# A change to a kernel

A Trainium2 kernel in raw Bass. Each change is traced through the code before it is run; then its result is given, and at the end why.

## The inputs

From the reference program:

~~~python
kernel_name = 'mk_conv_preact_d2_conv_nchw512_r4_75d9f8'
~~~

The reference program's inputs, by name, type and shape:

~~~text
x: float32 [32, 128, 28, 28]
L0_conv_weight: float32 [128, 128, 3, 3]
L0_conv_bias: float32 [128]
L0_conv_mask_weight: float32 [128]
L0_conv_filter: float32 [128, 1]
L1_conv_ln_w: float32 [128]
L1_conv_ln_b: float32 [128]
L1_conv_q_w: float32 [128, 128]
L1_conv_k_w: float32 [128, 128]
L1_conv_v_w: float32 [128, 128]
L1_conv_o_w: float32 [128, 128]
L1_conv_W1: float32 [8, 16, 16]
L1_conv_b1: float32 [8, 1, 16]
L1_conv_ttt_ln_w: float32 [8, 16]
L1_conv_ttt_ln_b: float32 [8, 16]
L1_conv_lr_w: float32 [8, 1, 128]
L1_conv_lr_b: float32 [8, 1, 1]
L1_conv_tok_idx_delta: float32 [16]
L1_conv_post_w: float32 [128]
L1_conv_post_b: float32 [128]
~~~

## The kernel

This version passes the check below. Parts that the changes do not touch are left out, as marked.

~~~python
from contextlib import ExitStack
import numpy as np
import concourse.bass as bass
from concourse import mybir
ALU = mybir.AluOpType
ACT = mybir.ActivationFunctionType
AX = mybir.AxisListType
F32 = mybir.dt.float32
F16 = mybir.dt.float16
B, C, H, W = 32, 128, 28, 28
HW = H * W
PH, PW = H + 2, W + 2
GN_CH = 4
NH, HD, CS = 8, 16, 16
GB = 8
NG = B // GB
# ... lines 17 to 35 left out
class Steps:
    def __init__(self, sem, names):
        self.sem, self.names = sem, names.split()
    def count(self, name, turn):
        return turn * len(self.names) + self.names.index(name) + 1
class Step:
    def __init__(self, sem):
        self.sem = sem
    def count(self, turn):
        return turn + 1
class Landed:
    def __init__(self, sems, transfers=1):
        self.sems, self.each = sems, 16 * transfers
    def sem(self, turn):
        return self.sems[turn % len(self.sems)]
    def count(self, turn):
        return (turn // len(self.sems) + 1) * self.each
# ... lines 53 to 55 left out
    def cut(self, shape, dt=F32):
# ... lines 57 to 69 left out
def program(nc, x, convw, vecs, wqkvl, wo, rows, w1b1, gmat, ramp, ident, causal, blk, invtok, rope, out):
    ctx = ExitStack()
    with ctx:
# ... lines 73 to 123 left out
        mbd = second.cut([NG, NH, GB, CS, 2], F16)
        ktqt1 = second.cut([2, NG, NH, GB, CS, 2], F16)
        ktqt0 = second.cut([2, NG, NH, GB, CS, 2], F16)
# ... lines 127 to 130 left out
        blocks = kqk[:, :].rearrange("p (o g h b d a) -> p o g h b d a", o=3, g=NG, h=NH, b=GB, a=2)
# ... lines 132 to 171 left out
        hl16 = scan.cut([2, 2, NG, C, 2], F16)
# ... lines 173 to 178 left out
        kqt16 = scan.cut([2, NG, NH, CS, 2], F16)
        mc16 = scan.cut([NG * C, 2], F16)
# ... lines 181 to 199 left out
        s_group = [sem(f"x_group_{q}_loaded") for q in range(NG)]
# ... lines 201 to 212 left out
        s_x2 = [sem(f"x2_group_{q}_stored") for q in range(NG)]
        s_xs = [sem(f"xs_buffer_{k}_stored") for k in range(2)]
        s_xs_early = sem("xs_first_half_landed")
        bn1 = steps("image_stats", "half0 half1 image aggr")
# ... lines 217 to 227 left out
        ev_v = steps("conv_added", "half0 half1 bn0 bn1 image aggr")
# ... lines 229 to 245 left out
        rope_sin_done = step("rope_sin")
        rope_sum_done = step("rope_sum")
        qk_high_done = step("qk_high")
        qk_low_done = step("qk_low")
        q_out_done = step("q_out")
        k_scaled_done = step("k_scaled")
        target_done = step("target")
        fold_k_done = step("fold_k")
        fold_q_done = step("fold_q")
        kt_copy_done = step("kt_copy")
        qt_copy_done = step("qt_copy")
        k_dot_q_done = step("k_dot_q")
        m_mask_done = step("m_mask")
        m_high_done = step("m_high")
        m_low_done = step("m_low")
        z_done = step("z")
        z_square_done = step("z_square")
        z_sum_done = step("z_sum")
        z_root_done = step("z_root")
        z_inverse_done = step("z_inverse")
        z_hat_done = step("z_hat")
        z_rate_done = step("z_rate")
        g_scaled_done = step("g_scaled")
        g_hat_done = step("g_hat")
        g_dot_done = step("g_dot")
        g_means_done = step("g_means")
        g_along_done = step("g_along")
        g_centre_done = step("g_centre")
        g_both_done = step("g_both")
        g_rated_done = step("g_rated")
        g_high_done = step("g_high")
        g_low_done = step("g_low")
        b_step_done = step("b_step")
        b_high_done = step("b_high")
        b_low_done = step("b_low")
        grad_done = step("grad")
        w_step_done = step("w_step")
        w_high_done = step("w_high")
        w_low_done = step("w_low")
        o_done = step("o")
        o_square_done = step("o_square")
        o_sum_done = step("o_sum")
        o_root_done = step("o_root")
        o_inverse_done = step("o_inverse")
        o_hat_done = step("o_hat")
        o_scaled_done = step("o_scaled")
        o_sum_q_done = step("o_sum_q")
        post_stats_done = step("post_stats")
        post_aggr_done = step("post_aggr")
        post_root_done = step("post_root")
        post_inverse_done = step("post_inverse")
        post_norm_done = step("post_norm")
        post_turn_done = step("post_turn")
        post_copy_done = step("post_copy")
        out_project_done = step("out_project")
        final_done = step("final")
        block = ctx.enter_context(nc.Block())
        N_CONST = 6
        N_PREP = 23
        N_FOLDED = 11
        def image_of(b):
            return xres[:, b % RING, :]
        def heads(ap):
            return ap.rearrange("p (h d) -> p h d", d=HD)
        def over_dims(ap):
            n = ap.shape[1]
            return ap.rearrange("p (h o) -> p h o", o=1).to_broadcast([128, n, HD])
        def over_pair(ap):
            return ap.rearrange("p (o c) -> p o c", o=1).to_broadcast([128, GP, C])
        def pair(ap):
            return ap.rearrange("p (g c) -> p g c", g=GP)
        def guard(f):
            return lambda s, *k: f(s, *k) if 0 <= s < NS else None
# ... lines 319 to 328 stand in the diff
                sp.dma_start(dst, src).then_inc(s_first, 16)
            for k in range(GB // 2):
                sp.dma_start(xres[:, 2 * k:2 * k + 2, :], x[2 * k:2 * k + 2].rearrange("b c n -> c b n")).then_inc(s_pair[0][k], 16)
            sp.dma_start(convw_s.rearrange("c t o -> c (t o)"), convw).then_inc(s_convw, 16)
            sp.wait_ge(s_first, 48)
            for dst, src in ((row[:, :], rows), (wo_s[:, :], wo), (wqkvl_s, wqkvl), (ident_s[:, :], ident),
                             (blk_s, blk), (causal_s, causal), (invtok_s, invtok),
                             (rope_s[:, :, :, :].rearrange("p a n d -> p (a n d)"), rope),
                             (w1b1_s.rearrange("p a c -> p (a c)"), w1b1)):
                sp.dma_start(dst, src).then_inc(s_tables, 16)
            for q in (1, 2):
                sp.dma_start(xres[:, q * GB:(q + 1) * GB, :], x[q * GB:(q + 1) * GB].rearrange("b c n -> c b n")).then_inc(s_group[q], 16)
            def x2_store(q):
                sp.wait_ge(ev_v.sem, ev_v.count("half1", GB * q + GB - 1))
                at = (GB * q) % RING
                if q == NG - 1:
                    sp.dma_start(x2_t.rearrange("b c n -> c b n"), xres[:, at:at + GB, :]).then_inc(s_x2[q], 16)
                else:
                    for k in range(GB):
                        sp.dma_start(x2_d[:, :, GB * q + k, :].rearrange("n c t -> c n t"),
                                     xres[:, at + k, :].rearrange("c (n t) -> c n t", t=CS)).then_inc(s_x2[q], 16)
            def xs_store(b):
                sp.wait_ge(xs_p.sem, xs_p.count(b))
                part = xs16[:, b % 2, :, :].rearrange("c n a -> c (n a)")
                if b >= FRONT:
                    sp.dma_start(xs_t[b - FRONT], part).then_inc(s_xs[b % 2], 16)
                else:
                    sp.dma_start(xs_d[:, :, b, :].rearrange("n c e -> c n e"),
                                 part.rearrange("c (n e) -> c n e", e=2 * CS)).then_inc(s_xs[b % 2], 16)
            for b in range(B):
                if b % GB == 0 and b > 0:
                    x2_store(b // GB - 1)
                for i in scaled_at(b):
                    xs_store(i)
                    if i < GB and i % 2 == 1:
                        if i == 1:
                            sp.wait_ge(s_x2[0], 16 * GB)
                        sp.wait_ge(xs_a.sem, xs_a.count("whole", i))
                        k = i // 2
                        sp.dma_start(xres[:, 2 * k:2 * k + 2, :], x[24 + 2 * k:26 + 2 * k].rearrange("b c n -> c b n")).then_inc(s_pair[1][k], 16)
            def xs_load(c, first, last):
                if last <= FRONT:
                    return sp.dma_start(xs_in[:, c % 2, first:last, :, :].rearrange("c b t a -> c (b t a)"),
                                        xs_d[c, :, first:last, :].rearrange("c b e -> c (b e)"))
                return sp.dma_start(xs_in[:, c % 2, first:last, :, :].rearrange("c b t a -> c b (t a)"),
                                    xs_t[:, :, 2 * CS * c:2 * CS * (c + 1)].rearrange("b c e -> c b e"))
            for k in range(2):
                sp.wait_ge(s_xs[k], 16 * (B // 4))
            sp.wait_ge(cv_t.sem, cv_t.count("half1", B - 1))
            xs_load(0, 0, B // 2).then_inc(s_xs_early, 16)
            x2_store(NG - 1)
            for b in range(B - GB, B):
                xs_store(b)
            for k in range(2):
                sp.wait_ge(s_xs[k], 16 * (B // 2))
            xs_load(0, B // 2, FRONT).then_inc(xs_landed.sem(0), 16)
            xs_load(0, FRONT, B).then_inc(xs_landed.sem(0), 16)
            @guard_chunk
            def xs_next(c):
                if c == 0:
                    return
                if c >= 2:
                    sp.wait_ge(rate_project_done.sem, rate_project_done.count(c - 2))
                    sp.wait_ge(project_done.sem, project_done.count(2 * (c - 2) + 1))
                xs_load(c, 0, FRONT).then_inc(xs_landed.sem(c), 16)
                xs_load(c, FRONT, B).then_inc(xs_landed.sem(c), 16)
            @guard_chunk
            def kq_spread(c):
                sp.wait_ge(qk_low_done.sem, qk_low_done.count(2 * c + 1))
                sp.wait_ge(qk_high_done.sem, qk_high_done.count(2 * c + 1))
                if c == 0:
                    sp.wait_ge(s_kq_zero, 1)
                if c >= 1:
# ... lines 402 to 437 left out
            def turn(k):
# ... lines 439 to 442 left out
            for k in range(NCH + 4):
                turn(k)
# ... lines 445 to 447 left out
        def _(pool):
# ... lines 449 to 565 left out
            def turn(k):
# ... lines 567 to 578 left out
                rope_sin(2 * k)
                o_scaled(2 * k - 6)
                o_sum_q(2 * k - 6)
                rope_sum(2 * k)
                b_low(2 * k - 5)
                w_low(2 * k - 5)
                g_scaled(2 * k - 4)
                g_hat(2 * k - 4)
                g_dot(2 * k - 4)
                k_scaled(2 * k)
                target(2 * k)
                q_out(2 * k)
                g_both(2 * k - 4)
                g_scaled(2 * k - 3)
            for k in range(NCH + 4):
                turn(k)
        @block.scalar
        def _(act):
            act.wait_ge(s_const, N_CONST)
            def gn_root(i, first, n):
                act.wait_ge(gn_p.sem, gn_p.count("var", i))
                act.activation(gstd[:, first:first + n], p_gn[:, B:B + n], ACT.Sqrt, bias=eps_s[:, 0:1]).then_inc(gn_s.sem, 1)
            def normalise(b):
                if b >= 4:
                    act.wait_ge(cv_k.sem, cv_k.count(b - 4))
                act.activation(gx[:, b % 4, :], image_of(b), ACT.Identity, bias=gshift[:, b:b + 1],
                               scale=gscale[:, b:b + 1], accum_out=tot[:, b % 4:b % 4 + 1]).then_inc(cv_g.sem, 1)
            def add_bias(b):
                act.wait_ge(cv_g.sem, cv_g.count("gx", b))
                act.activation(image_of(b), image_of(b), ACT.Identity, bias=vec[:, V_BIAS:V_BIAS + 1]).then_inc(cv_g.sem, 1)
            def mask_parts(b):
                p = b % 2
                act.wait_ge(cv_v.sem, cv_v.count("dist", b))
                flat = ab[:, p, :, :].rearrange("c a i -> c (a i)")
                act.activation(flat, flat, ACT.Abs).then_inc(cv_m.sem, 1)
                act.wait_ge(cv_m.sem, cv_m.count("absd", b))
                act.activation(ab[:, p, 0, :], ab[:, p, 0, :], ACT.Identity, bias=eps_s[:, 4:5], scale=mwn[:, 0:1]).then_inc(cv_m.sem, 1)
                act.activation(ab[:, p, 1, :], ab[:, p, 1, :], ACT.Copy, scale=mwn[:, 0:1]).then_inc(cv_m.sem, 1)
            def relu(b):
                act.wait_ge(cv_k.sem, cv_k.count(b))
                act.activation(xm[:, b % 2, :], xm[:, b % 2, :], ACT.Relu).then_inc(cv_s.sem, 1)
                act.wait_ge(cv_s.sem, cv_s.count("relu", b))
                if b >= 2:
                    act.wait_ge(cv_t.sem, cv_t.count("half1", b - 2))
                act.activation(pad[:, b % 2, 0, 1:H + 1, 1:W + 1], xm[:, b % 2, :].rearrange("p (i j) -> p i j", j=W),
                               ACT.Copy).then_inc(cv_s.sem, 1)
            def scaled(b):
                act.wait_ge(gn_v.sem, gn_v.count("shift", 8 if b >= 3 * GB else 2 * (b // GB) + 3))
                if b >= 2:
                    act.wait_ge(xs_p.sem, xs_p.count(b - 2))
                act.activation(xs32[:, b % 2, :], image_of(b), ACT.Identity, bias=gshift[:, b:b + 1],
                               scale=gscale[:, b:b + 1]).then_inc(xs_a.sem, 1)
                act.wait_ge(xs_a.sem, xs_a.count("whole", b))
                if b >= 2:
                    act.wait_ge(s_xs[b % 2], 16 * (b // 2))
                act.activation(xs16[:, b % 2, :, 0], xs32[:, b % 2, :], ACT.Copy).then_inc(xs_a.sem, 1)
            gn_root(0, 0, 2)
            act.wait_ge(gn_v.sem, gn_v.count("shift", 0))
            normalise(0)
            normalise(1)
            act.wait_ge(s_convw, 16)
            act.activation(convw16[:, 0, :, :], convw_s, ACT.Copy, scale=CONV_SCALE).then_inc(cw.sem, 1)
            mask_parts(0)
            add_bias(0)
            mask_parts(1)
            relu(0)
            add_bias(1)
            relu(1)
            gn_root(1, 2, GB - 2)
            act.wait_ge(gn_v.sem, gn_v.count("shift", 1))
            normalise(2)
            add_bias(2)
# ... lines 651 to 665 stand in the diff
                    mask_parts(b + 3)
                for k in scaled_at(b):
                    scaled(k)
            gn_root(8, GB * (NG - 1), GB)
            for b in range(B - GB, B):
                scaled(b)
            act.wait_ge(s_prep, N_PREP)
            @guard
            def x_square(s):
                act.wait_ge(project_done.sem, project_done.count(s))
                if s >= 2:
                    act.wait_ge(ln_root_done.sem, ln_root_done.count(s - 2))
                for k in range(GP):
                    last = act.activation(p_j[k][:, 3 * C:4 * C], p_j[k][:, 3 * C:4 * C], ACT.Square, accum_out=lssq[:, s % 2, k:k + 1])
                last.then_inc(x_square_done.sem, 1)
            @guard
            def ln_root(s):
                act.wait_ge(x_square_done.sem, x_square_done.count(s))
                if s >= 2:
                    act.wait_ge(ln_inverse_done.sem, ln_inverse_done.count(s - 2))
                act.activation(lstd[:, s % 2, :], lssq[:, s % 2, :], ACT.Sqrt, bias=eps_s[:, 3:4],
                               scale=W_SCALE * W_SCALE / C).then_inc(ln_root_done.sem, 1)
            @guard
            def qk_high(s):
                c, g = s // 2, GP * (s % 2)
                act.wait_ge(rope_sum_done.sem, rope_sum_done.count(s))
                if c >= 2:
                    act.wait_ge(kq_landed.sem(c - 2), kq_landed.count(c - 2))
                for o in range(2):
                    at = o if c % 2 == 1 else 1 - o
                    last = act.activation(hl16[:, c % 2, at, g:g + GP, :, 0], pair(qk[:, o, :]), ACT.Copy)
                last.then_inc(qk_high_done.sem, 1)
            @guard_chunk
            def rate_gate(c):
                act.wait_ge(rate_scaled_done.sem, rate_scaled_done.count(c))
                if c >= 3:
                    act.wait_ge(z_rate_done.sem, z_rate_done.count(2 * (c - 3) + 1))
                act.activation(gate[:, c % 3, :, :, :].rearrange("p a g h -> p (a g h)"),
                               lgt[:, c % 3, :, :, :].rearrange("p a g h -> p (a g h)"), ACT.Sigmoid).then_inc(rate_gate_done.sem, 1)
            def turned_copy(s, o):
                g = GP * (s % 2)
                return act.activation(kqt16[:, o, g:g + GP, :, :, :].rearrange("p g h t a -> p g a (h t)"),
                                      p_kt[:, :].rearrange("p (g a n) -> p g a n", g=GP, a=2), ACT.Copy)
            @guard
            def kt_copy(s):
                c = s // 2
                act.wait_ge(fold_k_done.sem, fold_k_done.count(s))
                if c >= 1:
                    act.wait_ge(turned_landed.sem(c - 1), turned_landed.count(c - 1))
                turned_copy(s, 1).then_inc(kt_copy_done.sem, 1)
            @guard
            def qt_copy(s):
                c = s // 2
                act.wait_ge(fold_q_done.sem, fold_q_done.count(s))
                if c >= 1:
                    act.wait_ge(turned_landed.sem(c - 1), turned_landed.count(c - 1))
                    act.wait_ge(k_dot_q_done.sem, k_dot_q_done.count(c - 1))
                turned_copy(s, 0).then_inc(qt_copy_done.sem, 1)
            @guard_chunk
            def m_high(c):
                act.wait_ge(m_mask_done.sem, m_mask_done.count(c))
                if c >= 1:
                    act.wait_ge(m_landed.sem(c - 1), m_landed.count(c - 1))
                act.activation(mc16[:, :, 0], p_m[:, :], ACT.Copy).then_inc(m_high_done.sem, 1)
            @guard
            def z_square(s):
                act.wait_ge(z_done.sem, z_done.count(s))
                if s >= 1:
                    act.wait_ge(z_sum_done.sem, z_sum_done.count(s - 1))
                act.activation(sq, p_x[s % 2][:, 0:SC], ACT.Square).then_inc(z_square_done.sem, 1)
            @guard
            def z_root(s):
# ... lines 738 to 799 left out
            def xr_load(c):
                if c == 0:
                    for q in range(NG):
                        act.wait_ge(s_x2[q], 16 if q == NG - 1 else 16 * GB)
# ... lines 804 to 808 left out
            def turn(k):
# ... lines 810 to 843 left out
            for k in range(NCH + 5):
                turn(k)
        @block.vector
        def _(dve):
# ... lines 848 to 855 left out
            def gn_centre(i, first, n):
                cols = slice(first, first + n)
                dve.wait_ge(gn_p.sem, gn_p.count("mean", i))
                dve.tensor_tensor(mean_off[:, cols], mv[:, cols, 0], p_gn[:, 0:n], ALU.subtract).then_inc(gn_v.sem, 1)
                dve.wait_ge(gn_v.sem, gn_v.count("off", i))
                dve.tensor_tensor(cmb[:, cols], mean_off[:, cols], mean_off[:, cols], ALU.mult).then_inc(gn_v.sem, 1)
                dve.wait_ge(gn_v.sem, gn_v.count("sq", i))
                dve.tensor_tensor(cmb[:, cols], cmb[:, cols], mv[:, cols, 1], ALU.add).then_inc(gn_v.sem, 1)
            def gn_scale(i, first, n):
                cols = slice(first, first + n)
                dve.wait_ge(gn_s.sem, gn_s.count(i))
                dve.reciprocal(gscale[:, cols], gstd[:, cols]).then_inc(gn_v.sem, 1)
                dve.wait_ge(gn_v.sem, gn_v.count("scale", i))
                dve.scalar_tensor_tensor(out=gshift[:, cols], in0=p_gn[:, 0:n], scalar=-1.0, in1=gscale[:, cols],
                                         op0=ALU.mult, op1=ALU.mult).then_inc(gn_v.sem, 1)
# ... lines 871 to 923 left out
            def add_conv(b, h):
# ... lines 925 to 927 left out
                dve.scalar_tensor_tensor(out=part, in0=p_conv[b % 2][h][:, 0:HALF], scalar=1.0 / CONV_SCALE, in1=part,
                                         op0=ALU.mult, op1=ALU.add).then_inc(ev_v.sem, 1)
            @when_image
            def sum_half(b, h):
                dve.wait_ge(ev_v.sem, ev_v.count(f"half{h}", b))
                dve.bn_stats(bn[:, 1, h, :], image_of(b)[:, h * HALF:(h + 1) * HALF]).then_inc(ev_v.sem, 1)
            @when_image
            def sum_image(b):
                dve.wait_ge(ev_v.sem, ev_v.count("bn1", b))
                dve.bn_aggr(mv1[:, 1, :], bn[:, 1, :, :].rearrange("c h k -> c (h k)")).then_inc(ev_v.sem, 1)
            @when_image
            def sum_kept(b):
                dve.wait_ge(ev_v.sem, ev_v.count("image", b))
                dve.tensor_copy(mv[:, b, :], mv1[:, 1, :]).then_inc(ev_v.sem, 1)
# ... lines 942 to 948 left out
            def stats_first(b):
                if b % 2 == 0:
                    dve.wait_ge(s_pair[0][b // 2], 16)
                if b >= 1:
                    dve.wait_ge(bn1.sem, bn1.count("aggr", b - 1))
# ... lines 954 to 967 left out
            gn_centre(0, 0, 2)
            gn_scale(0, 0, 2)
# ... lines 970 to 982 left out
            gn_centre(1, 2, GB - 2)
            gn_scale(1, 2, GB - 2)
# ... lines 985 to 997 left out
            prepared(dve.tensor_tensor(g2[:, :], row[:, R_G:R_G + C], row[:, R_G:R_G + C], ALU.mult))
            w1f = w1b1_s.rearrange("p a c -> p (a c)")
            prepared(dve.tensor_reduce(wmean, heads(w1f), AX.X, ALU.add))
            prepared(dve.tensor_scalar(wmean, wmean, 1.0 / HD, None, ALU.mult))
            prepared(dve.tensor_tensor(heads(w1f), heads(w1f), over_dims(wmean), ALU.subtract))
            for k, (state, scale) in enumerate(((wst, STATE_SCALE), (bst, STATE_SCALE / CS))):
                start = w1b1_s[:, k, :].rearrange("p (o c) -> p o c", o=1).to_broadcast([128, NG, C])
                prepared(dve.tensor_scalar(state[:, :, :].rearrange("p k (g c) -> p (k g) c", c=C), start, scale, None, ALU.mult))
            for state, halves in ((wst, w16), (bst, b16)):
                prepared(dve.tensor_copy(halves[:, :, 0, 0, :], state[:, :, :]))
                prepared(dve.tensor_tensor(halves[:, :, 0, 1, :], state[:, :, :], halves[:, :, 0, 0, :], ALU.subtract))
            prepared(dve.tensor_copy(wg, wqkvl_s))
            prepared(dve.tensor_tensor(wg[:, 2 * C:3 * C], wqkvl_s[:, 2 * C:3 * C], row[:, R_G:R_G + C], ALU.mult))
            prepared(dve.tensor_scalar(wc, wg, vec[:, V_LNW:V_LNW + 1], None, ALU.mult))
            prepared(dve.tensor_scalar(ln_rep, ident_s[:, :], 0.0, vec[:, V_LNB:V_LNB + 1], ALU.mult, ALU.add))
            prepared(dve.tensor_scalar(mean_m, ident_s[:, :], 0.0, 1.0 / C, ALU.mult, ALU.add))
            prepared(dve.tensor_scalar(wa16[:, 3 * C:4 * C], ident_s[:, :], -1.0 / C, None, ALU.add))
            prepared(dve.tensor_scalar(wo_p[:, :], wo_s[:, :], vec[:, V_PW:V_PW + 1], None, ALU.mult))
            assert done[0] == N_PREP, done[0]
            def fold_weights():
                n = [0]
                def folded(ins):
                    n[0] += 1
                    ins.then_inc(s_folded, 1)
                    dve.wait_ge(s_folded, n[0])
                dve.wait_ge(s_fold, 4)
                folded(dve.tensor_tensor(ln_rep, row[:, R_G:R_G + C], row[:, R_B:R_B + C], ALU.mult))
                folded(dve.tensor_copy(bias[:, 0:2 * C], p_y[:, 0:2 * C]))
                folded(dve.tensor_tensor(bias[:, 2 * C:3 * C], p_y[:, 2 * C:3 * C], ln_rep, ALU.subtract))
                folded(dve.tensor_tensor(bias[:, 3 * C:PROJ], p_y[:, 3 * C:PROJ], row[:, R_LRB:R_LRB + NH], ALU.add))
                folded(dve.tensor_tensor(whi, wc, p_x[0][:, 0:PROJ], ALU.subtract))
                folded(dve.tensor_scalar(wa16[:, 0:3 * C], whi[:, 0:3 * C], W_SCALE, None, ALU.mult))
                folded(dve.scalar_tensor_tensor(out=wb16[:, :], in0=whi[:, 0:3 * C], scalar=W_SCALE, in1=wa16[:, 0:3 * C],
                                                op0=ALU.mult, op1=ALU.subtract))
                folded(dve.tensor_scalar(wl16[:, 0, :], whi[:, 3 * C:PROJ], W_SCALE, None, ALU.mult))
                folded(dve.scalar_tensor_tensor(out=wl16[:, 1, :], in0=whi[:, 3 * C:PROJ], scalar=W_SCALE, in1=wl16[:, 0, :],
                                                op0=ALU.mult, op1=ALU.subtract))
                folded(dve.tensor_copy(out_bias[:, :], p_x[1][:, 0:1]))
                folded(dve.tensor_tensor(wo_p[:, :], wo_p[:, :], p_x[1][:, SC:SC + C], ALU.subtract))
                assert n[0] == N_FOLDED
            def image(b):
                i, q = b % GB, b // GB
                n, m, e = b + 2, b + 3, b - 1
                turn = i == 4 and q < NG - 1
                second_turn = i == 1 and q > 0
                ahead = i < 4 and q < NG - 1
                c, d = GB * (q + 1) + 2 * i, GB * (q + 1) + 2 * i + 1
                if ahead and q + 1 < NG - 1:
                    dve.wait_ge(s_group[q + 1], 16)
                if ahead and q + 1 == NG - 1:
                    dve.wait_ge(s_pair[1][i], 16)
                masked(n)
                mask_rows(m)
                if ahead:
                    dve.wait_ge(bn1.sem, bn1.count("aggr", c - 1))
                    stats_half(c, 0)
                mask_cols(m)
                mask_floor(m)
                sum_half(e, 0)
                mask_inverse(m)
                if ahead:
                    stats_half(c, 1)
                mask_ratio(m)
                sum_half(e, 1)
                mask_magic(m)
                if ahead:
                    stats_image(c)
                mask_dist(m)
                sum_image(e)
                if ahead:
                    stats_kept(c)
                sum_kept(e)
                if ahead:
# ... lines 1071 to 1090 stand in the diff
                    fold_weights()
            sum_half(B - 1, 0)
            sum_half(B - 1, 1)
            sum_image(B - 1)
            sum_kept(B - 1)
            dve.wait_ge(ev_v.sem, ev_v.count("aggr", B - 1))
            gn_centre(8, GB * (NG - 1), GB)
            gn_scale(8, GB * (NG - 1), GB)
            def zero_late():
                dve.wait_ge(xs_a.sem, xs_a.count("whole", B - 1))
                dve.wait_ge(s_x2[0], 16 * GB)
                dve.wait_ge(s_x2[1], 16 * GB)
                dve.wait_ge(s_x2[3], 16)
                dve.memset(ktqt1.rearrange("p o g h b t a -> p (o g h b t a)"), 0.0).then_inc(s_kt_zero[1], 1)
                dve.memset(mbd.rearrange("p g h b t a -> p (g h b t a)"), 0.0).then_inc(s_m_zero, 1)
            @guard
            def ln_inverse(s):
                dve.wait_ge(ln_root_done.sem, ln_root_done.count(s))
                if s >= 2:
                    dve.wait_ge(norm_done.sem, norm_done.count(s - 2))
                    dve.wait_ge(rate_scaled_done.sem, rate_scaled_done.count(s // 2 - 1))
                dve.reciprocal(lrstd[:, s % 2, :], lstd[:, s % 2, :]).then_inc(ln_inverse_done.sem, 1)
            @guard
            def norm(s):
                dve.wait_ge(ln_inverse_done.sem, ln_inverse_done.count(s))
                if s >= 1:
                    dve.wait_ge(rope_cos_done.sem, rope_cos_done.count(s - 1))
                    dve.wait_ge(rope_sin_done.sem, rope_sin_done.count(s - 1))
                    dve.wait_ge(target_done.sem, target_done.count(s - 1))
                for k in range(GP):
                    last = dve.scalar_tensor_tensor(out=nrm[:, :, k * C:(k + 1) * C], in0=p_j[k][:, 0:3 * C].rearrange("p (o c) -> p o c", c=C),
                                                    scalar=lrstd[:, s % 2, k:k + 1],
                                                    in1=bias[:, 0:3 * C].rearrange("p (o c) -> p o c", c=C), op0=ALU.mult, op1=ALU.add)
                last.then_inc(norm_done.sem, 1)
            @guard_chunk
            def rate_scaled(c):
                dve.wait_ge(rate_project_done.sem, rate_project_done.count(c))
                dve.wait_ge(ln_inverse_done.sem, ln_inverse_done.count(GP * c + 1))
                if c >= 3:
                    dve.wait_ge(rate_gate_done.sem, rate_gate_done.count(c - 3))
                for g in range(NG):
                    last = dve.scalar_tensor_tensor(out=lgt[:, c % 3, g // GP, g % GP, :], in0=p_m[:, g * NH:(g + 1) * NH],
                                                    scalar=lrstd[:, g // GP, g % GP:g % GP + 1], in1=bias[:, 3 * C:PROJ],
                                                    op0=ALU.mult, op1=ALU.add)
                last.then_inc(rate_scaled_done.sem, 1)
            @guard
            def rope_cos(s):
                n = s // 2
                dve.wait_ge(norm_done.sem, norm_done.count(s))
                if s >= 1:
                    dve.wait_ge(rope_sum_done.sem, rope_sum_done.count(s - 1))
                table = rope_s[:, 0, n, :].rearrange("p (o d) -> p o d", o=1).to_broadcast([128, 2 * GP * NH, HD])
                dve.tensor_tensor(heads(ra.rearrange("p o c -> p (o c)")), heads(nrm[:, 0:2, :].rearrange("p o c -> p (o c)")), table,
                                  ALU.mult).then_inc(rope_cos_done.sem, 1)
            @guard
            def qk_low(s):
                c, g = s // 2, GP * (s % 2)
                dve.wait_ge(qk_high_done.sem, qk_high_done.count(s))
                for o in range(2):
                    at = o if c % 2 == 1 else 1 - o
                    last = dve.tensor_tensor(hl16[:, c % 2, at, g:g + GP, :, 1], pair(qk[:, o, :]),
                                             hl16[:, c % 2, at, g:g + GP, :, 0], ALU.subtract)
                last.then_inc(qk_low_done.sem, 1)
            @guard_chunk
            def m_mask(c):
                dve.wait_ge(k_dot_q_done.sem, k_dot_q_done.count(c))
                dve.scalar_tensor_tensor(out=heads(p_m[:, :]), in0=heads(p_m[:, :]), scalar=1.0,
                                         in1=cmask[:, :].rearrange("p (o c) -> p o c", o=1).to_broadcast([128, NG * NH, CS]),
                                         op0=ALU.add, op1=ALU.mult).then_inc(m_mask_done.sem, 1)
            @guard_chunk
            def m_low(c):
                dve.wait_ge(m_high_done.sem, m_high_done.count(c))
                dve.tensor_tensor(mc16[:, :, 1], p_m[:, :], mc16[:, :, 0],
# ... lines 1164 to 1286 left out
            def turn(k):
# ... lines 1288 to 1301 left out
                z_hat(2 * k - 4)
                m_mask(k - 2)
                qk_low(2 * k)
                post_aggr(2 * k - 6)
                m_low(k - 2)
                z_rate(2 * k - 4)
                g_means(2 * k - 4)
                g_along(2 * k - 4)
                g_centre(2 * k - 4)
                o_sum(2 * k - 5)
                post_inverse(2 * k - 6)
                z_sum(2 * k - 3)
                o_inverse(2 * k - 5)
                g_rated(2 * k - 4)
                z_inverse(2 * k - 3)
                ln_inverse(2 * k + 1)
                z_hat(2 * k - 3)
                norm(2 * k + 1)
                g_low(2 * k - 4)
                rope_cos(2 * k + 1)
                o_hat(2 * k - 5)
                g_means(2 * k - 3)
                g_centre(2 * k - 3)
                g_along(2 * k - 3)
                b_step(2 * k - 4)
                z_rate(2 * k - 3)
                w_step(2 * k - 4)
                g_rated(2 * k - 3)
                rate_scaled(k)
                final(2 * k - 7)
                g_low(2 * k - 3)
                qk_low(2 * k + 1)
                post_stats(2 * k - 5)
                if k == 1:
                    zero_late()
            for k in range(NCH + 4):
                turn(k)
        @block.tensor
        def _(pe):
            def gn_mean(i, first, n):
                pe.matmul(p_gn[:, 0:n], gmat_s, mv[:, first:first + n, 0], start=True, stop=True).then_inc(gn_p.sem, 1)
            def gn_var(i, first, n):
                pe.wait_ge(gn_v.sem, gn_v.count("var", i))
                pe.matmul(p_gn[:, B:B + n], gmat_s, cmb[:, first:first + n], start=True, stop=True).then_inc(gn_p.sem, 1)
            def conv_half(b, h):
                pe.wait_ge(cv_p.sem, cv_p.count("lo", b))
                pe.wait_ge(cv_s.sem, cv_s.count("high", b))
                if b >= 2:
                    pe.wait_ge(ev_v.sem, ev_v.count(f"half{h}", b - 2))
                for t in range(9):
                    r, c = h * ROWS + t // 3, t % 3
                    for j, (w, a) in enumerate(HL):
                        mm = pe.matmul(p_conv[b % 2][h][:, 0:HALF].rearrange("o (i j) -> o i j", j=W), convw16[:, w, t, :],
                                       pad[:, b % 2, a, r:r + ROWS, c:c + W], start=(t == 0 and j == 0), stop=(t == 8 and j == 2))
                mm.then_inc(cv_t.sem, 1)
            def fold_tables():
                pe.wait_ge(s_prep, N_PREP)
                pe.matmul(p_y[:, 0:PROJ], ln_rep, wg, start=True, stop=True).then_inc(s_fold, 1)
                pe.matmul(p_x[0][:, 0:PROJ], mean_m, wc, start=True, stop=True).then_inc(s_fold, 1)
                pe.matmul(p_x[1][:, 0:1], wo_s[:, :], vec[:, V_PB:V_PB + 1], start=True, stop=True).then_inc(s_fold, 1)
                pe.matmul(p_x[1][:, SC:SC + C], mean_m, wo_p[:, :], start=True, stop=True).then_inc(s_fold, 1)
            pe.wait_ge(s_first, 48)
            pe.wait_ge(bn1.sem, bn1.count("aggr", 1))
            gn_mean(0, 0, 2)
            gn_var(0, 0, 2)
            pe.wait_ge(cw.sem, cw.count("low", 0))
            pe.wait_ge(s_const, N_CONST)
            for b in range(B):
                i, q = b % GB, b // GB
                turn = i == 4 and q < NG - 1
                second_turn = i == 1 and q > 0
                conv_half(b, 0)
# ... lines 1374 to 1392 stand in the diff
            gn_mean(8, GB * (NG - 1), GB)
            gn_var(8, GB * (NG - 1), GB)
            pe.wait_ge(s_folded, N_FOLDED)
            def tokens(s, k, a):
                first = (GP * (s % 2) + k) * GB
                return xs_in[:, (s // 2) % 2, first:first + GB, :, a].rearrange("c b t -> c (b t)")
            def k_block(c, g, h, a):
                return blocks[:, k_of[c % 2], g, h, :, :, a].rearrange("p b d -> p (b d)")
            def q_block(g, h, a):
                return blocks[:, 1, g, h, :, :, a].rearrange("p b d -> p (b d)")
            def kq_turned(c, o, g, h, a):
                return ktqt[c % 2][:, o, g, h, :, :, a].rearrange("p b t -> p (b t)")
            @guard
            def project(s):
                c = s // 2
                if s == 0:
                    pe.wait_ge(s_xs_early, 16)
                else:
                    pe.wait_ge(xs_landed.sem(c), xs_landed.count(c))
                if s == 0:
                    pe.wait_ge(ev_v.sem, ev_v.count("half1", B - 1))
                if s >= 1:
                    pe.wait_ge(norm_done.sem, norm_done.count(s - 1))
                for k in range(GP):
                    pe.matmul(p_j[k][:, 0:4 * C], tokens(s, k, 0), wa16[:, :], start=True, stop=False, skip_group_check=True)
                    pe.matmul(p_j[k][:, 0:4 * C], tokens(s, k, 1), wa16[:, :], start=False, stop=False, skip_group_check=True)
                    mm = pe.matmul(p_j[k][:, 0:3 * C], tokens(s, k, 0), wb16[:, :], start=False, stop=True, skip_group_check=True)
                mm.then_inc(project_done.sem, 1)
            @guard_chunk
            def rate_project(c):
                pe.wait_ge(xs_landed.sem(c), xs_landed.count(c))
                m_chunk = min(c - LEAD // 2, NCH - 1)
                if m_chunk >= 0:
                    pe.wait_ge(m_low_done.sem, m_low_done.count(m_chunk))
                    pe.wait_ge(m_high_done.sem, m_high_done.count(m_chunk))
                if c >= 1:
                    pe.wait_ge(rate_scaled_done.sem, rate_scaled_done.count(c - 1))
                for g in range(NG):
                    for j, (a, w) in enumerate(HL):
                        mm = pe.matmul(p_m[:, g * NH:(g + 1) * NH], tokens(GP * c + g // GP, g % GP, a), wl16[:, w, :],
                                       start=(j == 0), stop=(j == 2))
                mm.then_inc(rate_project_done.sem, 1)
            def fold(s, part_of):
                c, g = s // 2, GP * (s % 2)
                pe.wait_ge(kq_landed.sem(c), kq_landed.count(c))
                for k in range(GP):
                    for a in range(2):
                        for h in range(NH):
                            at = ((k * 2 + a) * NH + h) * CS
                            mm = pe.matmul(p_kt[:, at:at + CS], part_of(g + k, h, a), fold16[:, :], start=True, stop=True)
                return mm
            @guard
            def fold_k(s):
                if s % 2 == 1:
                    pe.wait_ge(kt_copy_done.sem, kt_copy_done.count(s - 1))
                elif s >= 1:
                    pe.wait_ge(qt_copy_done.sem, qt_copy_done.count(s - 1))
                fold(s, lambda g, h, a: k_block(s // 2, g, h, a)).then_inc(fold_k_done.sem, 1)
            @guard
            def fold_q(s):
                if s % 2 == 0:
                    pe.wait_ge(kt_copy_done.sem, kt_copy_done.count(s + 1))
                else:
                    pe.wait_ge(qt_copy_done.sem, qt_copy_done.count(s - 1))
                fold(s, q_block).then_inc(fold_q_done.sem, 1)
            @guard_chunk
            def k_dot_q(c):
                pe.wait_ge(turned_landed.sem(c), turned_landed.count(c))
                pe.wait_ge(rate_scaled_done.sem, rate_scaled_done.count(min(c + LEAD // 2 - 1, NCH - 1)))
                if c >= 1:
                    pe.wait_ge(m_low_done.sem, m_low_done.count(c - 1))
                for g in range(NG):
# ... lines 1465 to 1535 left out
            def turn(k):
# ... lines 1537 to 1554 left out
            for k in range(NCH + 5):
                turn(k)
# ... lines 1557 to 1600 left out
~~~

## The check

Each version is built for the chip and then run in the instruction-level simulator with its race detector on. The run must end, and the outputs must be finite and agree with the reference within bounds. A version can fail by a data race, a semaphore race, a deadlock, NaN or inf, wrong values, a read of memory that it has not written, or a refusal by the build. The simulator fills memory that was never written with NaN and refuses most reads of bytes that still belong to an earlier tile.

## Change 1, to the kernel above

~~~diff
--- before.py
+++ after.py
@@ -319,10 +319,10 @@
         def guard_chunk(f):
             return lambda c, *k: f(c, *k) if 0 <= c < NCH else None
         def scaled_at(b):
-            q, i = (b - 2) // GB - 1, (b - 2) % GB
-            if q < 0 or i > 5:
+            q, i = (b - 3) // GB - 1, (b - 3) % GB
+            if q < 0 or i > 4:
                 return []
-            return [GB * q + k for k in ([i] if i < 4 else [4 + 2 * (i - 4), 5 + 2 * (i - 4)])]
+            return [GB * q + k for k in ([i] if i < 2 else [2 * i - 2, 2 * i - 1])]
         @block.sync
         def _(sp):
             for dst, src in ((vec[:, :], vecs), (gmat_s, gmat), (ramp_s.rearrange("c a i -> c (a i)"), ramp)):
@@ -651,15 +651,15 @@
             mask_parts(2)
             for b in range(B):
                 i, q = b % GB, b // GB
+                if i == 5 and q < NG - 1:
+                    gn_root(2 * q + 2, GB * (q + 1), GB)
+                if i == 2 and q > 0:
+                    gn_root(2 * q + 1, GB * (q - 1), GB)
                 if b + 3 < B:
                     if (b + 3) % GB == 0:
                         act.wait_ge(gn_v.sem, gn_v.count("shift", 2 * ((b + 3) // GB)))
                     normalise(b + 3)
                     add_bias(b + 3)
-                if i == 4 and q < NG - 1:
-                    gn_root(2 * q + 2, GB * (q + 1), GB)
-                if i == 1 and q > 0:
-                    gn_root(2 * q + 1, GB * (q - 1), GB)
                 if b + 2 < B:
                     relu(b + 2)
                 if b + 3 < B:
@@ -1071,20 +1071,20 @@
                     dve.wait_ge(bn1.sem, bn1.count("aggr", c))
                     stats_half(d, 0)
                     stats_half(d, 1)
-                if turn:
-                    gn_centre(2 * q + 2, GB * (q + 1), GB)
-                if second_turn:
-                    gn_centre(2 * q + 1, GB * (q - 1), GB)
                 add_conv(b, 0)
+                if i == 5 and q < NG - 1:
+                    gn_scale(2 * q + 2, GB * (q + 1), GB)
+                if i == 2 and q > 0:
+                    gn_scale(2 * q + 1, GB * (q - 1), GB)
                 if ahead:
                     stats_image(d)
                 add_conv(b, 1)
                 if ahead:
                     stats_kept(d)
                 if turn:
-                    gn_scale(2 * q + 2, GB * (q + 1), GB)
+                    gn_centre(2 * q + 2, GB * (q + 1), GB)
                 if second_turn:
-                    gn_scale(2 * q + 1, GB * (q - 1), GB)
+                    gn_centre(2 * q + 1, GB * (q - 1), GB)
             for b in range(B):
                 image(b)
                 if b == 5:
@@ -1374,19 +1374,19 @@
                 if b == 0:
                     pe.wait_ge(bn1.sem, bn1.count("aggr", GB - 1))
                     gn_mean(1, 2, GB - 2)
+                if i == 5 and q < NG - 1:
+                    gn_var(2 * q + 2, GB * (q + 1), GB)
+                if i == 2 and q > 0:
+                    gn_var(2 * q + 1, GB * (q - 1), GB)
+                conv_half(b, 1)
+                if b == 0:
+                    gn_var(1, 2, GB - 2)
                 if turn:
                     pe.wait_ge(bn1.sem, bn1.count("aggr", GB * (q + 2) - 1))
                     gn_mean(2 * q + 2, GB * (q + 1), GB)
                 if second_turn:
                     pe.wait_ge(ev_v.sem, ev_v.count("aggr", GB * q - 1))
                     gn_mean(2 * q + 1, GB * (q - 1), GB)
-                conv_half(b, 1)
-                if b == 0:
-                    gn_var(1, 2, GB - 2)
-                if turn:
-                    gn_var(2 * q + 2, GB * (q + 1), GB)
-                if second_turn:
-                    gn_var(2 * q + 1, GB * (q - 1), GB)
                 if b == 2:
                     fold_tables()
             pe.wait_ge(ev_v.sem, ev_v.count("aggr", B - 1))
~~~

### Trace

1. The diff, hunk by hunk.
 - `scaled_at`: index base moves from b-2 to b-3. Five turns per group instead of six, with sizes 1, 1, 2, 2, 2. It drives ACT `scaled` (xs32, xs16, xs_a) and the sync queue's `xs_store` and xres reload.
 - ACT loop: `gn_root(2q+2)` moves from i == 4 to i == 5, and `gn_root(2q+1)` from i == 1 to i == 2. Both now stand before `normalise(b + 3)`. They touch gstd, p_gn[:, B:], gn_p and gn_s.
 - DVE `image`: `gn_centre` moves from before `add_conv(b, 0)` to the end of the same image. `gn_scale` moves from that image's end to the next image, after `add_conv(b, 0)`. They touch mean_off, cmb, gscale, gshift and gn_v.
 - PE loop: `gn_mean` moves after `conv_half(b, 1)`. `gn_var` moves to the next b, between the conv halves.

2. Does `scaled_at` still cover every image once?
 For b = 11 the pair is q = 0, i = 0, giving [0]; b = 12 gives [1]; b = 13 gives [2, 3]; b = 14 gives [4, 5]; b = 15 gives [6, 7].
 For b = 16, (13 // 8) - 1 = 0 with i = 5 gives [].
 Group 1 runs at b = 19..23 and group 2 at b = 27..31, ending with [22, 23] at b = 31. Images 24..31 come from the tail loop. The cover is complete and the order is ascending, so the counts of xs_a and xs_p keep their meaning.

3. Is gn_v still incremented in the order its names give?
 DVE issues centre 2 at the end of image(4), scale 2 in image(5), centre 3 at image(9), scale 3 at image(10), centre 4 at image(12), scale 4 at image(13). Then 5 runs at 17/18, 6 at 20/21, 7 at 25/26, and 8 in the tail. Each centre is followed by its own scale before the next centre, so off, sq, var, scale, shift stay in sequence. gn_s and gn_p keep ascending indices too.

4. Can a later `gn_mean` overwrite p_gn[:, 0:n] before `gn_scale` has read it?
 `gn_mean(3)` at PE b = 9 waits `ev_v.count("aggr", 7)`, which `sum_kept(7)` gives in image(8), after `gn_scale(2)` in image(5).
 `gn_mean(4)` at b = 12 waits bn1 aggr of image 23, produced in image(11), where d = 16 + 6 + 1 = 23. That follows `gn_scale(3)` in image(10).
 `gn_mean(8)` waits aggr 31, after image(26). In program order every overwrite stays behind its reader, and the distance is at least one whole image.

5. The PE side at the first moved turn, b = 4 and 5.
 PE issues conv(4,0), conv(4,1), mean 2, conv(5,0), var 2, conv(5,1). DVE image(4) runs add_conv(4,0), add_conv(4,1), then centre 2, which waits for mean 2. PE reaches mean 2 without needing centre 2.
 conv(5,0) waits `cv_s.count("high", 5)`, from `relu(5)` in ACT's b = 3, and the pool's low part of 5. Then `gn_var(2)` waits var 2 from the end of image(4). No cycle appears here.

6. ACT at b = 5.
 The order is now `gn_root(2, 8, 8)`, then `b + 3 = 8`, where `(b + 3) % GB == 0` holds. So it executes `act.wait_ge(gn_v.sem, gn_v.count("shift", 2))` and then `normalise(8)`.
 With five names (off, sq, var, scale, shift) the value awaited is 2*5 + 5 = 15. gn_root(2) completes from PE's var 2. ACT then stands at shift 2 until DVE runs `gn_scale(2)`.

7. Where is `gn_scale(2)` in DVE's stream?
 It stands in image(5), after `add_conv(5, 0)`. Ahead of it in the same image, with `m = b + 3 = 8`, come `mask_rows(8)`, `mask_cols(8)`, `mask_floor(8)`, `mask_inverse(8)`, `mask_ratio(8)`, `mask_magic(8)` and `mask_dist(8)`.
 Question: do these need `normalise(8)`?

8. The bodies of the mask functions are left out, so the dependence is judged from printed lines.
 `normalise(b)` writes gx[:, b % 4, :] and, through accum_out, tot[:, b % 4]. No printed line outside the omitted mask code reads tot. The chain of rows, cols, floor, inverse, ratio, dist is a weighted position divided by a total, and `mask_parts(b)` then takes the Abs of the distances.
 ACT's prologue puts `normalise(0)` before `mask_parts(0)`. In its loop `normalise(b + 3)` precedes `mask_parts(b + 3)`, which waits `cv_v.count("dist", b + 3)`. The mask of image 8 is therefore made from the normalised image 8, and DVE must wait for `cv_g.count("gx", 8)` before its rows step.

9. The cycle then follows.
 DVE image(5) stands in the mask chain of image 8, waiting for gx 8. ACT stands before `normalise(8)`, waiting for shift 2. Shift 2 comes only from `gn_scale(2)`, which is behind that mask chain on DVE's in-order queue. Neither engine has another route.
 Before the change, `gn_scale(2)` closed image(4), one image ahead of `mask_rows(8)`, and ACT's b = 5 wait was met.

10. Could the mask chain of image 8 run without a wait on gx?
 Then gx and tot would be read by DVE before ACT could write them, and the mask of image 8 would be made from old values. In the starting version, where `gn_scale(2)` stands ahead of `mask_rows(8)`, nothing would then order the two, a race, and it passes, so a wait must exist in the omitted lines.

11. Other trips.
 At b = 13 ACT waits shift 4 for `normalise(16)`, while scale 4 is in image(13) behind `mask_rows(16)`. At b = 21 the same holds with shift 6 and image 24. The pattern repeats for every group.
 The second turns (3, 5, 7) feed only `scaled`. `scaled(0)` at ACT b = 11 waits shift 3, given in image(10), which is harmless.

12. Weighing.
 Coverage, increment order and p_gn reuse close. The move of `gn_scale(2q+2)` into image i == 5 puts it behind the mask of the first image of the next group, whose normalisation needs that very shift. The stop is certain on every schedule, first at b = 5, with no output written by then. The mask functions' exact wait is unseen, and its need is implied by the data. The forecast is a deadlock between ACT and DVE, with PE, pool and sync stopping behind them.

Verdict before the run: it deadlocks (chance of passing: 4 in 100).

### Result

The version deadlocked.

~~~text
DeadlockException: Deadlock detected!
simulate(): machine quiescent with 17 timeline(s) still parked — deadlock:
  core 0 I-12671: parked on SemWait { wait: SyncWait { sync_type: semaphore, id: 135, ant_name: Some("image_normalised"), wait_mode: sem_ge_imm, wait_value: Some(17), wait_reg: None }, receive_overhead_ns: 11 }
  core 0 I-21926: parked on SemWait { wait: SyncWait { sync_type: semaphore, id: 140, ant_name: Some("conv_pool"), wait_mode: sem_ge_imm, wait_value: Some(16), wait_reg: None }, receive_overhead_ns: 12 }
  core 0 I-2219: parked on SemWait { wait: SyncWait { sync_type: semaphore, id: 136, ant_name: Some("conv_scalar"), wait_mode: sem_ge_imm, wait_value: Some(16), wait_reg: None }, receive_overhead_ns: 35 }
[cut]
~~~

## Trying a fix

Step 9 of the trace found this cycle. The parked `image_normalised` wait for 17 is `cv_g.count("gx", 8)`, 2*8 + 1. `gn_scale(2)` must therefore run before `mask_rows(8)`; after `masked(7)` in image(5), it still stays one image behind `gn_centre(2)`.

~~~diff
--- before.py
+++ after.py
@@ -1048,4 +1048,6 @@
                     dve.wait_ge(s_pair[1][i], 16)
                 masked(n)
+                if i == 5 and q < NG - 1:
+                    gn_scale(2 * q + 2, GB * (q + 1), GB)
                 mask_rows(m)
                 if ahead:
@@ -1073,6 +1075,4 @@
                     stats_half(d, 1)
                 add_conv(b, 0)
-                if i == 5 and q < NG - 1:
-                    gn_scale(2 * q + 2, GB * (q + 1), GB)
                 if i == 2 and q > 0:
                     gn_scale(2 * q + 1, GB * (q - 1), GB)
~~~

At b = 5, root 2 needs var 2, which PE issues after `conv_half(5, 0)`; that needs only `relu(5)`, its low part and image 3's sum. So shift 2 arrives before `mask_rows(8)`, likewise at b = 13 and 21. The `gn_v` order is unchanged, and scales 3, 5, 7 gate only `scaled`. The remaining risk is the left-out pool code, whose xs work likely follows the changed `scaled_at`, and a race that the deadlock hid. Chance of passing: 88 in 100.

The patched version passed the check.

The pass bears out the cycle and the cure. All three even turns of `image` now put the scale between `masked(n)` and `mask_rows(m)`; no trip was run alone. Given up is the change's placing of these scales behind the mask steps of image `m` and `add_conv(b, 0)`. "must therefore run before `mask_rows(8)`" goes beyond the printed lines: which mask step waits is left out. What the forecast calls "image 3's sum" is the wait for `half0` of image 3, which `add_conv(3, 0)` gives, not a `sum_half` or `sum_image` step. `gn_var(2)` itself also waits for `gn_v.count("var", 2)`, which `gn_centre(2)` gives at the end of image(4). The patched version was not run on a chip.

## Why change 1 failed

The rule comes from the code plus a page of the Trainium skill, on PSUM: ScalarE and VectorE queues are strict FIFO, so neither can pass its blocked instruction. A wait is never met if its producer stands, on its own queue, behind a wait for something that the waiting engine issues only after its own wait. Before the change `gn_scale(2)` ended the image with i == 4, whose masks reach only image 7. A chip would hang too (not run).

The trace in hindsight. The forecast of a deadlock was right. Steps 6, 7 and 9 decided it, and they hold. Recounted: `shift` 2 is 2*5 + 5 = 15, the `scaled_at` cover is complete, and the later trips at b = 13 and 21 have the same order. Steps 8 to 10 rested on left-out mask bodies and inferred the wait on `gx` from the dataflow; the message fits that wait, though it does not name the queue that holds it. The five names of `gn_v` were also taken from the order of increments, not from the declaration. The patched version keeps the new `scaled_at`, the moved odd turns and the later means, variances, centres and roots; of the even turns only the scale moves forward, within the same image.

To carry over. When a producing step is moved later on an in-order queue in a software-pipelined loop, check what stands ahead of it there, with lookahead indices in numbers, against what its consumer engine must still issue after its wait. Here a lookahead of three images made i == 4 the last image in which the scale can stand after the mask steps; in i == 5 it has to stand ahead of the mask step that waits for the new image.
